# A change to a kernel

A Trainium2 kernel in Tile. Each change is traced through the code before it is run; then its result is given, and at the end why.

## The inputs

From the reference program:

~~~python
kernel_name = 'mk_adj_resnorm_d4_adj_512_c2cbe0'
~~~

The reference program's inputs, by name, type and shape:

~~~text
x: float32 [128, 128, 512]
adj: float32 [128, 128]
L0_gnn_weight: float32 [512, 512]
L0_gnn_bias: float32 [512]
L1_gnn_W: float32 [512, 512]
L1_gnn_a: float32 [1024, 1]
L1_gnn_beta: float32 [1]
L2_gnn_b: float32 [128]
L3_gnn_w_qkv: float32 [512, 1536]
L3_gnn_w_proj: float32 [512, 512]
L3_gnn_b_proj: float32 [512]
L3_gnn_ln_gamma: float32 [512]
L3_gnn_ln_beta: float32 [512]
~~~

## The kernel

This version passes the check below.

~~~python
from contextlib import ExitStack
import concourse.bass as bass
import concourse.tile as tile
from concourse import mybir
from concourse._compat import with_exitstack
from concourse.masks import make_identity
F32 = mybir.dt.float32
AF = mybir.ActivationFunctionType
ALU = mybir.AluOpType
AX = mybir.AxisListType
PSUM = bass.MemoryType.PSUM
ENG = mybir.EngineType
P = 128
D = 512
K = D // P
G = 2
H = 8
HD = D // H
S = 32
Q = P // S
ALPHA = 0.2
EPS = 1e-5
MASKED = -1e30
BUFS = {
    "tr": 3, "mm": 5,
    "x": 16, "yT": 4, "z": 2, "e": 2, "et": 1, "eT": 2, "ex": 2, "xT": 2, "v": 6, "qkT": 3,
    "pr": 2, "pt": 1, "xt": 2, "prT": 2, "oT": 2, "o": 2,
}
TAIL = 8
LATER = 12
MARGIN = 1.0
LAND, ROW_LAND = 2.0, 0.0053
class Event:
    def __init__(self, count=1):
        self.left, self.at, self.chains = count, 0.0, []
class Plan:
    def __init__(self):
        self.free, self.requests = {}, []
        self.slots = {name: [0.0] * n for name, n in BUFS.items()}
        self.next = dict.fromkeys(BUFS, 0)
        self.now = 0.0
    def use(self, engine, work, take=None, late=0.05, urgent=False, follow=False):
        names = take if callable(take) else lambda: (take,) if take else ()
        return engine, work, names, late, 0 if follow else 1 if urgent else 2
    def start(self, chain, rank):
        self.step({"chain": chain, "rank": rank, "ready": self.now}, None)
    def done(self, event, late=0.0):
        event.left -= 1
        event.at = max(event.at, self.now + late)
        if not event.left:
            for r in event.chains:
                r["ready"] = max(r["ready"], event.at)
                self.step(r, None)
    def give(self, slot):
        name, i = slot
        self.slots[name][i] = self.now
    def step(self, r, value):
        for want in iter(lambda: r["chain"].send(value), None):
            if not isinstance(want, Event):
                r["want"] = want
                self.requests.append(r)
                return
            if want.left:
                want.chains.append(r)
                return
            r["ready"], value = max(r["ready"], want.at), None
    def at(self, r):
        engine, _, take, _, order = r["want"]
        early = min(MARGIN, r["ready"] / 20) if engine == "PE" and order else 0.0
        t = max(r["ready"] + early, self.free.get(engine, 0.0))
        names = take()
        for n, name in enumerate(names):
            i = (self.next[name] + names[:n].count(name)) % BUFS[name]
            t = max(t, self.slots[name][i])
        return t
    def run(self):
        while self.requests:
            t, _, _, n = min(
                (self.at(r), r["want"][4], r["rank"], n) for n, r in enumerate(self.requests)
            )
            assert t < float("inf"), "the chains wait for each other"
            r = self.requests.pop(n)
            engine, work, take, late, _ = r["want"]
            self.free[engine] = t + work
            self.now = r["ready"] = t + work + late
            got = []
            for name in take():
                i = self.next[name]
                self.slots[name][i] = float("inf")
                self.next[name] = (i + 1) % BUFS[name]
                got.append((name, i))
            self.step(r, got[0] if len(got) == 1 else got)
@with_exitstack
def gnn_stack_kernel(
    ctx: ExitStack,
    tc: tile.TileContext,
    x: bass.AP,
    adj: bass.AP,
    w0: bass.AP,
    bias0: bass.AP,
    w1: bass.AP,
    a: bass.AP,
    beta1: bass.AP,
    b2: bass.AP,
    w_qkv: bass.AP,
    w_proj: bass.AP,
    b_proj: bass.AP,
    gamma: bass.AP,
    beta3: bass.AP,
    out: bass.AP,
):
    nc = tc.nc
    NB = x.shape[0]
    dram = ctx.enter_context(tc.tile_pool(name="dram", bufs=4, space=bass.MemoryType.DRAM))
    const = ctx.enter_context(tc.tile_pool(name="const", bufs=1))
    work = ctx.enter_context(tc.tile_pool(name="work", bufs=2))
    small = ctx.enter_context(tc.tile_pool(name="small", bufs=12))
    one = ctx.enter_context(tc.tile_pool(name="one", bufs=1))
    ps = ctx.enter_context(tc.tile_pool(name="ps", bufs=1, space=PSUM))
    plan = Plan()
    use, give, done = plan.use, plan.give, plan.done
    def buf(shape, name):
        return work.tile(shape, F32, name=name, bufs=BUFS[name])
    def bank(shape, name):
        return ps.tile(shape, F32, name=name, bufs=BUFS[name])
    def rows(src, n):
        return bass.AP(tensor=src.tensor, offset=src.offset, ap=[[0, P], [1, n]])
    def mean_rstd(src):
        yield use("DVE", 1.03)
        st = small.tile([P, 6], F32, name="st")
        nc.vector.bn_stats(st, src)
        mv = small.tile([P, 2], F32, name="mv")
        nc.vector.bn_aggr(mv, st)
        ve = small.tile([P, 1], F32, name="ve")
        nc.vector.tensor_scalar(ve, mv[:, 1:2], EPS, None, op0=ALU.add)
        yield use("POOL", 0.65, late=0.1, urgent=True)
        rstd = small.tile([P, 1], F32, name="rstd")
        nc.gpsimd.tensor_tensor(rstd, ve, neghalf, op=ALU.pow)
        return mv, rstd
    def layernorm_act(xb):
        mv, rstd = yield from mean_rstd(xb)
        yield use("DVE", 0.21)
        nmr = small.tile([P, 1], F32, name="nmr")
        nc.vector.tensor_scalar(nmr, mv[:, 0:1], rstd, -1.0, op0=ALU.mult, op1=ALU.mult)
        yield use("ACT", 0.81)
        nc.scalar.activation(xb, xb, AF.Identity, bias=nmr, scale=rstd)
    def layernorm_dve(xb):
        mv, rstd = yield from mean_rstd(xb)
        yield use("DVE", 0.67)
        nc.vector.tensor_scalar(xb, xb, mv[:, 0:1], rstd, op0=ALU.subtract, op1=ALU.mult)
    def pool_add(dst, other, event, after=None):
        if after:
            yield after
        yield use("POOL", 1.4)
        nc.gpsimd.tensor_tensor(dst, dst, other, op=ALU.add)
        done(event)
    def product(lhs, rhs):
        p = bank([P, D], "mm")
        for k in range(K):
            nc.tensor.matmul(p, lhs(k), rhs(k), start=(k == 0), stop=(k == K - 1))
        return p
    def mixed(xb, nodes):
        b0, b1 = yield use("PE", 0.91, lambda: ("tr", "yT"), late=0.2)
        p = bank([P, K, P], "tr")
        for k in range(K):
            nc.tensor.matmul(p[:, k, :], xb[:, k * P : (k + 1) * P], nodes, start=True, stop=True)
        yield use("ACT", 0.6, urgent=True)
        yT = buf([P, K, P], "yT")
        nc.scalar.copy(yT, p)
        give(b0)
        return yT, b1
    def to_rows(turned, scratch):
        nc.sync.dma_start(scratch, turned)
    def from_rows(dst, scratch):
        nc.sync.dma_start(dst, scratch.rearrange("(a r) c f -> (r c) a f", a=Q))
    ident = const.tile([P, P], F32, name="ident")
    make_identity(nc, ident)
    neghalf = const.tile([P, 1], F32, name="neghalf")
    nc.gpsimd.memset(neghalf, -0.5)
    adj_sb = const.tile([P, P], F32, name="adj_sb")
    adjT = const.tile([P, P], F32, name="adjT")
    adj_cols = const.tile([P, Q, S], F32, name="adj_cols")
    ident_cols = const.tile([P, Q, S], F32, name="ident_cols")
    maskb = const.tile([P, P], F32, name="maskb")
    beta_id = const.tile([P, P], F32, name="beta_id")
    wa_rows = const.tile([P, 2, D], F32, name="wa_rows")
    beta1_sb = const.tile([P, 1], F32, name="beta1_sb")
    b2_sb = const.tile([P, 1], F32, name="b2_sb")
    w0_sb = const.tile([P, K, D], F32, name="w0_sb")
    w1_sb = const.tile([P, K, D], F32, name="w1_sb")
    wqkv_sb = const.tile([P, K, 3 * D], F32, name="wqkv_sb")
    wproj_sb = const.tile([P, K, D], F32, name="wproj_sb")
    bias0_sb = const.tile([P, D], F32, name="bias0_sb")
    bproj_sb = const.tile([P, D], F32, name="bproj_sb")
    gamma_sb = const.tile([P, D], F32, name="gamma_sb")
    beta3_sb = const.tile([P, D], F32, name="beta3_sb")
    xs, x_slot = {}, {}
    loaded = [Event() for _ in range(NB)]
    adj_in, adj_ready, bias0_in, w1_in = (Event() for _ in range(4))
    w0_chunk = [Event() for _ in range(K)]
    scalars_in, w3_in, wa_ready = (Event() for _ in range(3))
    queue = [LAND]
    def landing(event, rows_of_2k):
        queue[0] = max(queue[0], plan.now + LAND) + rows_of_2k * ROW_LAND
        done(event, queue[0] - plan.now)
    def load(i):
        x_slot[i] = yield use("SP", 0.5, "x")
        xs[i] = buf([P, D], "x")
        nc.sync.dma_start(xs[i], x[i])
        landing(loaded[i], P)
    def matrix(dst, src):
        nc.sync.dma_start(dst, src.rearrange("(k p) o -> p k o", p=P))
    def loads():
        yield use("SP", 0.4)
        nc.sync.dma_start(adj_sb, adj)
        landing(adj_in, P // 4)
        yield from load(0)
        for k in range(K):
            yield use("SP", 0.4)
            nc.sync.dma_start(w0_sb[:, k, :], w0[k * P : (k + 1) * P])
            landing(w0_chunk[k], P)
        yield from load(1)
        yield use("SP", 0.4)
        nc.sync.dma_start(bias0_sb, rows(bias0, D))
        landing(bias0_in, P)
        for i in range(2, 4):
            yield from load(i)
        slot = yield use("SP", 1.0, "pr")
        matrix(w1_sb, w1)
        a_sb = buf([P, H, P], "pr").rearrange("p (s k) f -> p s (k f)", s=2)
        nc.sync.dma_start(a_sb, rows(a, 2 * D).rearrange("p (s f) -> p s f", s=2))
        landing(w1_in, (K + 2) * P)
        plan.start(logit_rows(a_sb, slot), 0)
        for i in range(4, 8):
            yield from load(i)
        yield use("SP", 1.0)
        nc.sync.dma_start(beta1_sb, rows(beta1, 1))
        nc.sync.dma_start(
            b2_sb, bass.AP(tensor=b2.tensor, offset=b2.offset, ap=[[1, P], [1, 1]])
        )
        landing(scalars_in, 2 * P)
        for i in range(8, 12):
            yield from load(i)
        yield use("SP", 2.5)
        for q in range(Q):
            nc.sync.dma_start(
                wqkv_sb[q::Q], w_qkv[q * P : (q + 1) * P].rearrange("(k r) o -> r k o", r=S)
            )
        matrix(wproj_sb, w_proj)
        for dst, src in ((bproj_sb, b_proj), (gamma_sb, gamma), (beta3_sb, beta3)):
            nc.sync.dma_start(dst, rows(src, D))
        landing(w3_in, (4 * K + 3) * P)
        for i in range(12, NB):
            yield from load(i)
    def adjacency():
        b0 = yield use("PE", 2.5, "tr")
        p = bank([P, K, P], "tr")
        for i in range(12):
            nc.tensor.transpose(p[:, i % K, :], ident, ident)
        give(b0)
        yield adj_in
        b0 = yield use("PE", 0.3, "tr", late=0.2, urgent=True)
        p = bank([P, K, P], "tr")
        nc.tensor.transpose(p[:, 0, :], adj_sb, ident)
        yield use("DVE", 0.3)
        nc.vector.tensor_copy(adjT, p[:, 0, :])
        give(b0)
        done(adj_ready)
        yield scalars_in
        yield use("DVE", 1.2)
        nc.vector.tensor_copy(adj_cols, adj_sb.rearrange("p (r c) -> p c r", c=Q))
        nc.vector.tensor_copy(ident_cols, ident.rearrange("p (r c) -> p c r", c=Q))
        nc.vector.tensor_scalar(
            maskb, adj_cols.rearrange("p c r -> p (c r)"), 0.0, MASKED,
            op0=ALU.is_equal, op1=ALU.mult,
        )
        nc.vector.tensor_scalar(
            beta_id, ident_cols.rearrange("p c r -> p (c r)"), beta1_sb, None, op0=ALU.mult
        )
    def logit_rows(a_sb, slot):
        yield w1_in
        wa = const.tile([P, K, 2], F32, name="wa")
        for s in range(2):
            for k in range(K):
                yield use("DVE", 0.8)
                scr = one.tile([P, D], F32, name="scr")
                nc.vector.scalar_tensor_tensor(
                    scr, w1_sb[:, k, :], 1.0, a_sb[:, s, :], op0=ALU.mult, op1=ALU.mult,
                    accum_out=wa[:, k, s : s + 1],
                )
        give(slot)
        for s in range(2):
            b0 = yield use("PE", 0.5, "tr", late=0.2, urgent=True)
            p = bank([P, K, P], "tr")
            for k in range(K):
                nc.tensor.transpose(p[:, k, :], wa[:, k, s : s + 1].to_broadcast([P, P]), ident)
            yield use("DVE", 0.7, urgent=True)
            nc.vector.tensor_copy(wa_rows[:, s, :], p.rearrange("p k f -> p (k f)"))
            give(b0)
        done(wa_ready)
    class Group:
        def __init__(self):
            self.s = small.tile([P, G, 2], F32, name="s")
            self.logits = [Event(2) for _ in range(G // 2)]
            self.attention = [Event() for _ in range(G // 2)]
            self.turned, self.qk = Event(G), Event(K)
            self.rows, self.attended = ([Event() for _ in range(G)] for _ in range(2))
            self.scored = [Event() for _ in range(G)]
            self.heads, self.o, self.prT, self.sc = {}, {}, [], {}
            self.eT, self.xT, self.qkT, self.slot, self.left = {}, None, None, {}, {}
        def read(self, name, of):
            self.left[name] = self.left.get(name, of) - 1
            if not self.left[name]:
                give(self.slot[name])
    groups = {}
    def group(g):
        if g not in groups:
            groups[g] = Group()
            for h in range(G // 2):
                plan.start(attention1(groups[g], h), g * G + 2 * h - (8 if g * G >= NB - 8 else 0))
            for n in range(K):
                plan.start(query_key(groups[g], n // 2 * 2 + K * (n % 2)), g * G + n / K - (8 if g * G >= NB - 8 else 0))
            rank = g * G - (8 if g * G >= NB - 8 else 0)
            if g * G < NB - TAIL:
                plan.start(tiled(groups[g], groups.get(g - 1)), rank)
            else:
                for b in range(G):
                    plan.start(tiled(groups[g], None, (b,)), rank)
            if g * G >= NB - TAIL - G:
                for bs in ((0, 1),) if g * G < NB - G else ((0,), (1,)):
                    plan.start(attend(groups[g], bs), rank)
        return groups[g]
    def attention1(gr, h):
        yield gr.logits[h]
        yield scalars_in
        s = gr.s
        yield use("DVE", 0.2)
        st = small.tile([P, 2, Q, S // Q], F32, name="s2")
        nc.vector.transpose(
            st.rearrange("p i c u -> p i u c"),
            s[:, 2 * h : 2 * h + 2, 1:2, None].to_broadcast([P, 2, S // Q, Q]),
        )
        row = dram.tile([2 * Q, Q, S // Q], F32, name="s_d")
        yield use("SP", 0.5, late=2.0)
        nc.sync.dma_start(
            row.rearrange("j a u -> a j u"), st[::S].rearrange("p i c u -> p (i c) u")
        )
        bz = yield use("SP", 0.5, "z", late=2.2)
        z = buf([P, 2, P], "z")
        nc.sync.dma_start(
            z, row.rearrange("j a u -> (j a u)")[None, :].to_broadcast([P, 2 * P]).rearrange(
                "p (i f) -> p i f", i=2
            ),
        )
        be = yield use("DVE", 2.1, "e", urgent=True)
        nc.vector.tensor_tensor(
            z, z, s[:, 2 * h : 2 * h + 2, 0:1].to_broadcast([P, 2, P]), op=ALU.add
        )
        e = buf([P, 2, P], "e")
        nc.vector.scalar_tensor_tensor(e, z, ALPHA, z, op0=ALU.mult, op1=ALU.max)
        give(bz)
        nc.vector.tensor_tensor(
            e, e, adj_cols.rearrange("p c r -> p (c r)")[:, None, :].to_broadcast([P, 2, P]),
            op=ALU.mult,
        )
        nmx = small.tile([P, 2], F32, name="nmx")
        nc.vector.tensor_reduce(nmx, e, axis=AX.X, op=ALU.max, negate=True)
        yield use("ACT", 1.2)
        sums = small.tile([P, 2], F32, name="sums")
        for i in range(2):
            nc.scalar.activation(
                e[:, i, :], e[:, i, :], AF.Exp, bias=nmx[:, i : i + 1],
                accum_out=sums[:, i : i + 1],
            )
        bt = yield use("DVE", 1.5, "et")
        rs = small.tile([P, 2], F32, name="rs")
        nc.vector.reciprocal(rs, sums)
        et = buf([P, Q, 2, S], "et")
        for i in range(2):
            nc.vector.scalar_tensor_tensor(
                e[:, i, :], e[:, i, :], rs[:, i : i + 1], beta_id, op0=ALU.mult, op1=ALU.add
            )
            nc.vector.transpose(et[:, :, i, :], e[:, i, :].rearrange("p (c r) -> p c r", c=Q))
        give(be)
        scratch = dram.tile([P, Q, 2 * S], F32, name="e_d")
        yield use("SP", 0.5, late=2.0)
        to_rows(et.rearrange("p c i s -> p c (i s)"), scratch)
        give(bt)
        gr.slot[h] = yield use("SP", 0.5, "eT", late=2.6)
        eT = buf([P, Q, 2 * S], "eT")
        from_rows(eT, scratch)
        gr.eT[h] = eT.rearrange("p a (i s) -> p i a s", i=2)
        done(gr.attention[h])
    def query_key(gr, c):
        yield gr.turned
        yield w3_in
        got = yield use("PE", 3.46, lambda: ("mm",) if gr.qkT else ("mm", "qkT"), late=0.2)
        if gr.qkT is None:
            bp, gr.slot["qkT"] = got
            gr.qkT = buf([P, 2 * K, G * P], "qkT")
        else:
            bp = got
        p = bank([P, 2, G * P], "mm")
        for j in range(2):
            for k in range(K):
                nc.tensor.matmul(
                    p[:, j, :], wqkv_sb[:, k, (c + j) * P : (c + j + 1) * P], gr.xT[:, k, :],
                    start=(k == 0), stop=(k == K - 1),
                )
        gr.read("xT", G + K)
        yield use("ACT" if c < K else "DVE", 0.69, urgent=True)
        dst = gr.qkT[:, c : c + 2, :]
        if c < K:
            nc.scalar.mul(dst, p, HD**-0.5)
        else:
            nc.vector.tensor_copy(
                dst.rearrange("p j (b c r) -> p (j b) c r", b=G, c=Q),
                p.rearrange("p j (b r c) -> p (j b) c r", b=G, c=Q),
            )
        give(bp)
        done(gr.qk)
    def tiled(gr, before, bs=range(G)):
        yield gr.qk
        if before:
            for b in range(G):
                yield before.rows[b]
        n = len(bs)
        got = yield use(
            "PE", 0.25 + 0.88 * n + (0.88 * G + 0.15 if before else 0),
            lambda: ("mm", "mm", "pr") * n + ("tr", "oT") * (G if before else 0),
            late=0.0, urgent=True,
        )
        for b in bs:
            ps_b = [bank([P, K, P], "mm") for _ in range(2)]
            nodes = slice(b * P, (b + 1) * P)
            for c in range(K):
                for j in range(2):
                    rws = slice(j * HD, (j + 1) * HD)
                    nc.tensor.matmul(
                        ps_b[j][:, c, :], gr.qkT[rws, c, nodes], gr.qkT[rws, K + c, nodes],
                        start=True, stop=True,
                    )
            gr.read("qkT", G)
            gr.sc[b] = ps_b, got[:3]
            got = got[3:]
        if before:
            attends(before, range(G), got)
        for k, b in enumerate(bs):
            done(gr.scored[b], 0.15 - 0.88 * (n - 1 - k) - (0.88 * G + 0.3 if before else 0.15))
    def attend(gr, bs):
        for b in bs:
            yield gr.rows[b]
        slots = yield use(
            "PE", 0.25 + 0.88 * len(bs), lambda: ("tr", "oT") * len(bs), late=0.0, urgent=True
        )
        attends(gr, bs, slots)
    def attends(gr, bs, slots):
        for n, b in enumerate(bs):
            valued, prT, bt = gr.heads.pop(b)
            p = bank([P, K, P], "tr")
            for c in range(K):
                for j in range(2):
                    nc.tensor.matmul(
                        p[j * HD : (j + 1) * HD, c, :],
                        valued.v[:, (2 * c + j) * HD : (2 * c + j + 1) * HD],
                        prT[:, j * K + c], start=True, stop=True,
                    )
            give(bt)
            give(valued.slot)
            gr.o[b] = p, slots[2 * n], slots[2 * n + 1]
        for b in bs:
            done(gr.attended[b], 0.2)
    def values(i, gr, event):
        b = i % G
        yield gr.turned
        bp = yield use("PE", 3.46, "mm", late=0.2)
        p = product(
            lambda k: gr.xT[:, k, b * P : (b + 1) * P], lambda k: wqkv_sb[:, k, 2 * D :]
        )
        bv = yield use("ACT", 0.6, "v", urgent=True)
        event.v = buf([P, D], "v")
        nc.scalar.copy(event.v, p)
        give(bp)
        gr.read("xT", G + K)
        event.slot = bv
        done(event)
    def features(xt, bt, gr, b):
        scratch = dram.tile([P, Q, P], F32, name="x_d", bufs=8)
        yield use("SP", 0.5, late=2.3)
        to_rows(xt, scratch)
        give(bt)
        got = yield use("SP", 2.0, lambda: () if gr.xT else ("xT",), late=5.0)
        if gr.xT is None:
            gr.slot["xT"] = got
            gr.xT = buf([P, K, G * P], "xT")
        for a in range(Q):
            at = b * P + a * S
            nc.sync.dma_start(
                gr.xT[:, :, at : at + S],
                scratch[a * S : (a + 1) * S].rearrange("r q (k s) -> (r q) k s", k=K),
            )
        done(gr.turned)
    def batch(i):
        g, b = divmod(i, G)
        h = b // 2
        yield loaded[i]
        gr, xb = group(g), xs[i]
        yield adj_ready
        yT, by = yield from mixed(xb, adjT)
        biased = Event()
        plan.start(pool_add(xb, bias0_sb, biased, bias0_in), i)
        yield w0_chunk[1]
        bp = yield use("PE", 3.46, "mm", late=0.2)
        p = product(lambda k: yT[:, k, :], lambda k: w0_sb[:, k, :])
        give(by)
        yield biased
        yield use("DVE", 0.69, urgent=True)
        nc.vector.tensor_tensor(xb, p, xb, op=ALU.add)
        give(bp)
        yield from layernorm_act(xb)
        yield wa_ready
        yield use("DVE", 1.7)
        for j in range(2):
            scr = one.tile([P, D], F32, name="scr")
            nc.vector.scalar_tensor_tensor(
                scr, xb, 1.0, wa_rows[:, j, :], op0=ALU.mult, op1=ALU.mult,
                accum_out=gr.s[:, b, j : j + 1],
            )
        done(gr.logits[h])
        yield gr.attention[h]
        yT, by = yield from mixed(xb, gr.eT[h][:, b % 2])
        gr.read(h, 2)
        bp = yield use("PE", 3.46, "mm", late=0.2)
        p = product(lambda k: yT[:, k, :], lambda k: w1_sb[:, k, :])
        give(by)
        be = yield use("ACT", 0.6, "ex", urgent=True)
        ex = buf([P, D], "ex")
        nc.scalar.activation(ex, p, AF.Exp)
        yield use("DVE", 0.69, urgent=True)
        nc.vector.scalar_tensor_tensor(xb, p, 0.0, xb, op0=ALU.max, op1=ALU.add)
        give(bp)
        yield use("DVE", 0.8)
        nc.vector.scalar_tensor_tensor(xb, ex, 1.0, xb, op0=ALU.min, op1=ALU.add)
        give(be)
        yield from layernorm_act(xb)
        bp = yield use("PE", 0.88, "mm", late=0.2, urgent=True)
        p = bank([P, D], "mm")
        nc.tensor.matmul(p, adjT, xb, start=True, stop=True)
        yield use("DVE", 0.69, urgent=True)
        mx = small.tile([P, 1], F32, name="mx")
        nc.vector.tensor_reduce(mx, p, axis=AX.X, op=ALU.max)
        give(bp)
        yield use("DVE", 0.21)
        nc.vector.tensor_scalar(mx, mx, b2_sb, 0.0, op0=ALU.add, op1=ALU.max)
        yield use("ACT", 0.81)
        nc.scalar.activation(xb, xb, AF.Identity, bias=mx)
        yield from layernorm_dve(xb)
        bt = yield use("DVE", 0.71, "xt")
        xt = buf([P, Q, P], "xt")
        nc.vector.transpose(xt.rearrange("p q f -> p (q f)"), xb)
        plan.start(features(xt, bt, gr, b), i)
        biased = Event()
        plan.start(pool_add(xb, beta3_sb, biased), i)
        valued = Event()
        plan.start(values(i, gr, valued), i + LATER)
        yield gr.scored[b]
        sc, slots = gr.sc.pop(b)
        bpr = slots[2]
        for j in range(2):
            yield use("DVE", 0.69, urgent=True)
            pr = pr if j else buf([P, H, P], "pr")
            nc.vector.tensor_tensor(
                pr[:, j * K : (j + 1) * K], sc[j], maskb[:, None, :].to_broadcast([P, K, P]),
                op=ALU.add,
            )
            give(slots[j])
        yield use("DVE", 1.22)
        nmx = small.tile([P, H], F32, name="nmx3")
        nc.vector.tensor_reduce(nmx, pr, axis=AX.X, op=ALU.max, negate=True)
        sums = small.tile([P, H], F32, name="sums3")
        for j in range(H):
            yield use("ACT", 0.58)
            nc.scalar.activation(
                pr[:, j, :], pr[:, j, :], AF.Exp, bias=nmx[:, j : j + 1],
                accum_out=sums[:, j : j + 1],
            )
        yield use("DVE", 1.5)
        rs = small.tile([P, H], F32, name="rs3")
        nc.vector.reciprocal(rs, sums)
        nc.vector.tensor_tensor(pr, pr, rs[:, :, None].to_broadcast([P, H, P]), op=ALU.mult)
        bt = yield use("DVE", 1.24, "pt")
        pt = buf([P, Q, H, S], "pt")
        nc.vector.transpose(
            pt.rearrange("p c h s -> p h c s"), pr.rearrange("p h (c r) -> p h c r", c=Q)
        )
        give(bpr)
        scratch = dram.tile([P, Q, H * S], F32, name="p_d", bufs=8)
        yield use("SP", 0.5, late=2.8)
        to_rows(pt.rearrange("p c h s -> p c (h s)"), scratch)
        give(bt)
        got = yield use("SP", 0.5, lambda: () if gr.prT else ("prT",) * G, late=4.0)
        gr.prT = gr.prT or got
        bt = gr.prT.pop()
        prT = buf([P, Q, H * S], "prT")
        from_rows(prT, scratch)
        prT = prT.rearrange("p a (h s) -> p h a s", h=H)
        yield valued
        gr.heads[b] = valued, prT, bt
        done(gr.rows[b])
        yield gr.attended[b]
        p, ba, bo = gr.o.pop(b)
        yield use("ACT", 0.6, urgent=True)
        oT = buf([P, K, P], "oT")
        nc.scalar.copy(oT, p)
        give(ba)
        bp = yield use("PE", 3.46, "mm", late=0.2)
        p = product(lambda k: oT[:, k, :], lambda k: wproj_sb[:, k, :])
        give(bo)
        bo = yield use("DVE", 0.69, "o", urgent=True)
        o = buf([P, D], "o")
        nc.vector.tensor_tensor(o, p, bproj_sb, op=ALU.add)
        give(bp)
        yield biased
        added = Event()
        plan.start(pool_add(xb, o, added), i)
        mv, rstd = yield from mean_rstd(o)
        yield added
        yield use("DVE", 1.9)
        t1 = one.tile([P, D], F32, name="t1")
        nc.vector.scalar_tensor_tensor(
            t1, o, mv[:, 0:1], gamma_sb, op0=ALU.subtract, op1=ALU.mult
        )
        nc.vector.scalar_tensor_tensor(xb, t1, rstd, xb, op0=ALU.mult, op1=ALU.add)
        give(bo)
        yield from layernorm_dve(xb)
        yield use("SP", 0.5, late=3.0)
        nc.sync.dma_start(out[i], xb)
        give(x_slot[i])
    with tc.manual_schedule(
        engines={ENG.PE, ENG.DVE, ENG.Activation, ENG.Pool, ENG.SP}
    ):
        plan.start(loads(), 0)
        plan.start(adjacency(), 0)
        for i in range(NB):
            plan.start(batch(i), i if i < NB - 8 else i - 8)
        plan.run()
_INS = [
    "x", "adj", "L0_gnn_weight", "L0_gnn_bias", "L1_gnn_W", "L1_gnn_a", "L1_gnn_beta", "L2_gnn_b",
    "L3_gnn_w_qkv", "L3_gnn_w_proj", "L3_gnn_b_proj", "L3_gnn_ln_gamma", "L3_gnn_ln_beta",
]
def kernel(**inputs):
    import numpy as np
    import concourse.bacc as bacc
    from concourse.bass_utils import run_bass_kernel_spmd
    nc = bacc.Bacc("TRN2", target_bir_lowering=False, num_devices=1)
    arrays, args = {}, []
    for name in _INS:
        arr = np.ascontiguousarray(inputs[name])
        arrays[f"in_{name}"] = arr
        args.append(
            nc.dram_tensor(f"in_{name}", arr.shape, mybir.dt.from_np(arr.dtype), kind="ExternalInput").ap()
        )
    res = nc.dram_tensor("out_0", inputs["x"].shape, F32, kind="ExternalOutput").ap()
    with tile.TileContext(nc) as tc:
        gnn_stack_kernel(tc, *args, res)
    r = run_bass_kernel_spmd(nc, [arrays], core_ids=[0])
    return r.results[0]["out_0"]
~~~

## The check

Each version is built for the chip and then run in the instruction-level simulator with its race detector on. The run must end, and the outputs must be finite and agree with the reference within bounds. A version can fail by a data race, a semaphore race, a deadlock, NaN or inf, wrong values, a read of memory that it has not written, or a refusal by the build. The simulator fills memory that was never written with NaN and refuses most reads of bytes that still belong to an earlier tile. Tile gives a tile its slot at its first write; tiles of one tag take their slots in the order in which the code first writes them, while other ready work may be reordered; a deadlock over slots is found when the kernel is built.

## Change 1, to the kernel above

~~~diff
--- before.py
+++ after.py
@@ -26,6 +26,7 @@
     "x": 16, "yT": 4, "z": 2, "e": 2, "et": 1, "eT": 2, "ex": 2, "xT": 2, "v": 6, "qkT": 3,
     "pr": 2, "pt": 1, "xt": 2, "prT": 2, "oT": 2, "o": 2,
 }
+AHEAD = 8
 TAIL = 8
 LATER = 12
 MARGIN = 1.0
@@ -129,14 +130,32 @@
         yield use("DVE", 1.03)
         st = small.tile([P, 6], F32, name="st")
         nc.vector.bn_stats(st, src)
+        mv, ve = mean_var(st)
+        return mv, (yield from root(ve))
+    def mean_var(st):
         mv = small.tile([P, 2], F32, name="mv")
         nc.vector.bn_aggr(mv, st)
         ve = small.tile([P, 1], F32, name="ve")
         nc.vector.tensor_scalar(ve, mv[:, 1:2], EPS, None, op0=ALU.add)
-        yield use("POOL", 0.65, late=0.1, urgent=True)
+        return mv, ve
+    def root(ve, follow=False):
+        yield use("POOL", 0.65, late=0.1, urgent=True, follow=follow)
         rstd = small.tile([P, 1], F32, name="rstd")
         nc.gpsimd.tensor_tensor(rstd, ve, neghalf, op=ALU.pow)
-        return mv, rstd
+        return rstd
+    def mean_rstd_act(src, total):
+        yield use("DVE", 0.15, follow=True)
+        nm = small.tile([P, 1], F32, name="nm")
+        nc.vector.tensor_scalar(nm, total, -1.0 / D, None, op0=ALU.mult)
+        b = yield use("ACT", 1.0, "yT")
+        square = buf([P, D], "yT")
+        var = small.tile([P, 1], F32, name="var")
+        nc.scalar.activation(square, src, AF.Square, bias=nm, accum_out=var)
+        give(b)
+        yield use("DVE", 0.15, follow=True)
+        ve = small.tile([P, 1], F32, name="ve")
+        nc.vector.tensor_scalar(ve, var, 1.0 / D, EPS, op0=ALU.mult, op1=ALU.add)
+        return nm, (yield from root(ve))
     def layernorm_act(xb):
         mv, rstd = yield from mean_rstd(xb)
         yield use("DVE", 0.21)
@@ -159,14 +178,20 @@
         for k in range(K):
             nc.tensor.matmul(p, lhs(k), rhs(k), start=(k == 0), stop=(k == K - 1))
         return p
-    def mixed(xb, nodes):
+    def mixed(xb, nodes, first=False):
         b0, b1 = yield use("PE", 0.91, lambda: ("tr", "yT"), late=0.2)
         p = bank([P, K, P], "tr")
         for k in range(K):
             nc.tensor.matmul(p[:, k, :], xb[:, k * P : (k + 1) * P], nodes, start=True, stop=True)
-        yield use("ACT", 0.6, urgent=True)
         yT = buf([P, K, P], "yT")
-        nc.scalar.copy(yT, p)
+        if first:
+            yield use("DVE", 0.35, late=0.0)
+            nc.vector.tensor_copy(yT[:, : K // 2], p[:, : K // 2])
+            yield use("ACT", 0.05, urgent=True)
+            nc.scalar.copy(yT[:, K // 2 :], p[:, K // 2 :])
+        else:
+            yield use("ACT", 0.6, urgent=True)
+            nc.scalar.copy(yT, p)
         give(b0)
         return yT, b1
     def to_rows(turned, scratch):
@@ -203,10 +228,10 @@
     def landing(event, rows_of_2k):
         queue[0] = max(queue[0], plan.now + LAND) + rows_of_2k * ROW_LAND
         done(event, queue[0] - plan.now)
-    def load(i):
-        x_slot[i] = yield use("SP", 0.5, "x")
+    def load(i, engine="SP", queue=nc.sync):
+        x_slot[i] = yield use(engine, 0.5, "x")
         xs[i] = buf([P, D], "x")
-        nc.sync.dma_start(xs[i], x[i])
+        queue.dma_start(xs[i], x[i])
         landing(loaded[i], P)
     def matrix(dst, src):
         nc.sync.dma_start(dst, src.rearrange("(k p) o -> p k o", p=P))
@@ -214,7 +239,7 @@
         yield use("SP", 0.4)
         nc.sync.dma_start(adj_sb, adj)
         landing(adj_in, P // 4)
-        yield from load(0)
+        yield from load(0, "ACT", nc.scalar)
         for k in range(K):
             yield use("SP", 0.4)
             nc.sync.dma_start(w0_sb[:, k, :], w0[k * P : (k + 1) * P])
@@ -253,10 +278,12 @@
         for i in range(12, NB):
             yield from load(i)
     def adjacency():
-        b0 = yield use("PE", 2.5, "tr")
+        yield use("DVE", 0.1)
+        nc.vector.memset(maskb, 0.0)
+        b0 = yield use("PE", 2.0, "tr")
         p = bank([P, K, P], "tr")
-        for i in range(12):
-            nc.tensor.transpose(p[:, i % K, :], ident, ident)
+        for i in range(9):
+            nc.tensor.matmul(p[:, i % K, :], maskb, maskb, start=True, stop=True)
         give(b0)
         yield adj_in
         b0 = yield use("PE", 0.3, "tr", late=0.2, urgent=True)
@@ -317,10 +344,10 @@
         if g not in groups:
             groups[g] = Group()
             for h in range(G // 2):
-                plan.start(attention1(groups[g], h), g * G + 2 * h - (8 if g * G >= NB - 8 else 0))
+                plan.start(attention1(groups[g], h), g * G + 2 * h - (AHEAD if g * G >= NB - AHEAD else 0))
             for n in range(K):
-                plan.start(query_key(groups[g], n // 2 * 2 + K * (n % 2)), g * G + n / K - (8 if g * G >= NB - 8 else 0))
-            rank = g * G - (8 if g * G >= NB - 8 else 0)
+                plan.start(query_key(groups[g], n // 2 * 2 + K * (n % 2)), g * G + n / K - (AHEAD if g * G >= NB - AHEAD else 0))
+            rank = g * G - (AHEAD if g * G >= NB - AHEAD else 0)
             if g * G < NB - TAIL:
                 plan.start(tiled(groups[g], groups.get(g - 1)), rank)
             else:
@@ -506,7 +533,7 @@
         yield loaded[i]
         gr, xb = group(g), xs[i]
         yield adj_ready
-        yT, by = yield from mixed(xb, adjT)
+        yT, by = yield from mixed(xb, adjT, i == 0)
         biased = Event()
         plan.start(pool_add(xb, bias0_sb, biased, bias0_in), i)
         yield w0_chunk[1]
@@ -613,16 +640,23 @@
         oT = buf([P, K, P], "oT")
         nc.scalar.copy(oT, p)
         give(ba)
+        yield from (last if i == NB - 1 else late if i >= NB - 4 else usual)(
+            i, xb, oT, bo, biased
+        )
+    def add_rows(xb, o, biased, i):
+        yield biased
+        added = Event()
+        plan.start(pool_add(xb, o, added), i)
+        return added
+    def usual(i, xb, oT, b_oT, biased):
         bp = yield use("PE", 3.46, "mm", late=0.2)
         p = product(lambda k: oT[:, k, :], lambda k: wproj_sb[:, k, :])
-        give(bo)
+        give(b_oT)
         bo = yield use("DVE", 0.69, "o", urgent=True)
         o = buf([P, D], "o")
         nc.vector.tensor_tensor(o, p, bproj_sb, op=ALU.add)
         give(bp)
-        yield biased
-        added = Event()
-        plan.start(pool_add(xb, o, added), i)
+        added = yield from add_rows(xb, o, biased, i)
         mv, rstd = yield from mean_rstd(o)
         yield added
         yield use("DVE", 1.9)
@@ -636,13 +670,106 @@
         yield use("SP", 0.5, late=3.0)
         nc.sync.dma_start(out[i], xb)
         give(x_slot[i])
+    def late(i, xb, oT, b_oT, biased):
+        bp = yield use("PE", 3.46, "mm", late=0.2)
+        p = product(lambda k: oT[:, k, :], lambda k: wproj_sb[:, k, :])
+        give(b_oT)
+        bo = yield use("DVE", 0.77, "o", urgent=True)
+        o = buf([P, D], "o")
+        total = small.tile([P, 2], F32, name="total")
+        nc.vector.scalar_tensor_tensor(
+            o, p, 1.0, bproj_sb, op0=ALU.mult, op1=ALU.add, accum_out=total[:, 0:1]
+        )
+        give(bp)
+        added = yield from add_rows(xb, o, biased, i)
+        nm, rstd = yield from mean_rstd_act(o, total[:, 0:1])
+        yield use("DVE", 0.78)
+        t1 = one.tile([P, D], F32, name="t1")
+        nc.vector.scalar_tensor_tensor(t1, o, nm, gamma_sb, op0=ALU.add, op1=ALU.mult)
+        give(bo)
+        yield added
+        yield use("DVE", 0.9)
+        nc.vector.scalar_tensor_tensor(
+            xb, t1, rstd, xb, op0=ALU.mult, op1=ALU.add, accum_out=total[:, 1:2]
+        )
+        nm, rstd = yield from mean_rstd_act(xb, total[:, 1:2])
+        yield use("DVE", 0.21, follow=True)
+        nmr = small.tile([P, 1], F32, name="nmr")
+        nc.vector.tensor_scalar(nmr, nm, rstd, None, op0=ALU.mult)
+        yield use("ACT", 0.81)
+        nc.scalar.activation(xb, xb, AF.Identity, bias=nmr, scale=rstd)
+        yield use("SP", 0.5, late=3.0)
+        nc.sync.dma_start(out[i], xb)
+        give(x_slot[i])
+    def last(i, xb, oT, b_oT, biased):
+        halves = [slice(h * D // 2, (h + 1) * D // 2) for h in range(2)]
+        bp = yield use("PE", 1.73, "mm", late=0.2)
+        p = bank([P, D], "mm")
+        bo = None
+        st = small.tile([P, 2, 6], F32, name="st2")
+        done_half = [Event() for _ in halves]
+        def half(h):
+            for k in range(K):
+                nc.tensor.matmul(
+                    p[:, halves[h]], oT[:, k, :], wproj_sb[:, k, halves[h]],
+                    start=(k == 0), stop=(k == K - 1),
+                )
+        half(0)
+        done(done_half[0])
+        def second():
+            yield use("PE", 1.73, late=0.2, follow=True)
+            half(1)
+            give(b_oT)
+            done(done_half[1], 0.2)
+        plan.start(second(), i)
+        o = None
+        for h in range(2):
+            yield done_half[h]
+            got = yield use("DVE", 0.8, lambda: () if o else ("o",), late=0.0, follow=True)
+            if o is None:
+                bo, o = got, buf([P, D], "o")
+            nc.vector.tensor_tensor(o[:, halves[h]], p[:, halves[h]], bproj_sb[:, halves[h]], op=ALU.add)
+            nc.vector.bn_stats(st[:, h], o[:, halves[h]])
+        give(bp)
+        added = yield from add_rows(xb, o, biased, i)
+        yield use("DVE", 0.35, late=0.0, follow=True)
+        mv, ve = mean_var(st)
+        rooted, rstd = Event(), []
+        def scale():
+            rstd.append((yield from root(ve, follow=True)))
+            done(rooted)
+        plan.start(scale(), i)
+        yield use("DVE", 0.76, late=0.0, follow=True)
+        t1 = one.tile([P, D], F32, name="t1")
+        nc.vector.scalar_tensor_tensor(
+            t1, o, mv[:, 0:1], gamma_sb, op0=ALU.subtract, op1=ALU.mult
+        )
+        yield rooted
+        yield added
+        yield use("DVE", 1.8, late=0.0, follow=True)
+        nc.vector.scalar_tensor_tensor(xb, t1, rstd.pop(), xb, op0=ALU.mult, op1=ALU.add)
+        give(bo)
+        st = small.tile([P, 6], F32, name="st")
+        nc.vector.bn_stats(st, xb)
+        mv, ve = mean_var(st)
+        rstd = yield from root(ve, follow=True)
+        for h in range(2):
+            yield use("DVE", 0.3, late=0.0, follow=True)
+            nc.vector.tensor_scalar(
+                xb[:, halves[h]], xb[:, halves[h]], mv[:, 0:1], rstd,
+                op0=ALU.subtract, op1=ALU.mult,
+            )
+            plan.start(store_half(i, xb, halves[h]), i)
+    def store_half(i, xb, columns):
+        yield use("SP", 0.5)
+        nc.sync.dma_start(out[i, :, columns], xb[:, columns])
     with tc.manual_schedule(
         engines={ENG.PE, ENG.DVE, ENG.Activation, ENG.Pool, ENG.SP}
     ):
         plan.start(loads(), 0)
         plan.start(adjacency(), 0)
         for i in range(NB):
-            plan.start(batch(i), i if i < NB - 8 else i - 8)
+            plan.start(batch(i), i if i < NB - AHEAD else i - AHEAD)
         plan.run()
 _INS = [
     "x", "adj", "L0_gnn_weight", "L0_gnn_bias", "L1_gnn_W", "L1_gnn_a", "L1_gnn_beta", "L2_gnn_b",
~~~

### Trace

**Step 1. The hunks.**
- `AHEAD = 8` names an old literal; ranks and batch order use it.
- `mean_rstd` is split into `mean_var` and `root`. `mean_rstd_act` is new, with small tags `nm` and `var` and a `yT` slot.
- `mixed` creates `yT` before the evacuation yield. With `first`, DVE copies half and ACT the other.
- `load` takes an engine and a queue; `load(0)` goes to `nc.scalar`.
- `adjacency` clears `maskb` and warms PE with 9 matmuls on it.
- The batch tail becomes `usual`, `late` (NB-4 to NB-2) or `last` (NB-1), touching `mm`, `o`, `t1`, `total`, `st2` and `xb`.
- `store_half` stores half of the columns.

**Step 2. AHEAD and the split statistics.** `i - AHEAD` is still `i - 8`. `return mv, (yield from root(ve))` emits bn_stats, bn_aggr, the add and the power in their old order. Nothing changes here.

**Step 3. `mixed`.** For i = 0, DVE writes `yT[:, :2]` from `p[:, :2]`, then ACT writes `yT[:, 2:]` from `p[:, 2:]`. All four chunks are covered before `product` reads k = 0..3. Can the two reads of one `tr` bank collide? The Trainium skill's PSUM page says that reads against reads in one bank and quadrant collide, but Tile serializes two engines on one bank of a tensor. The early `buf` call takes no slot, since the first write takes it.

**Step 4. `load`.** Does the parameter `queue` hide the list `queue = [LAND]`? Only inside `load`; `landing` still sees the list. A plain DMA from ACT is HWDGE, and the DMA page puts plain copies there. The first `mixed` reads `xs[0]` through Tile's dependency.

**Step 5. Warm-up.** `nc.vector.memset(maskb, 0.0)` precedes the matmuls that read it, so no unwritten bytes reach PE. Trips i = 0, 4 and 8 write chunk 0, each with `start=True`; nobody reads `p`. The later write of `maskb` waits for those reads as an ordinary write after read on a tracked tile. Both operands are fp32 in SBUF, and the output chunk lies in one bank.

**Step 6. Arithmetic of `mean_rstd_act` and `late`.** `total[:, 0:1]` is the row sum of `o = p*1 + bproj`. Then `nm = -sum/512`, `var` = the sum of (src + nm)², and `ve = var/512 + EPS`. Next `t1 = (o + nm)*gamma` and `xb = t1*rstd + xb` after `yield added`, accumulating column 1. Finally `nmr = nm*rstd`, and Identity gives `xb*rstd + nm*rstd`. This equals the old formula. The accumulator output with `op1=ALU.mult` already served as a sum in `logit_rows`; with `op1=ALU.add` the code uses it as the row sum too, and the Trainium skill does not give that instruction's accumulate rule.

`square` is [P, 512] fp32 = 2048 bytes, the same as the other `yT` tiles. It is taken, written and given in one step. `total` needs three tiles of 12.

**Step 7. `give(bo)` in `late` before `yield added`.** The POOL add may still have to read `o`. Could a later `o` overwrite it? Tile's release depends on every accessor, so the new write would wait for POOL. That POOL add needs only `xb` and the `o` already written, so this wait alone makes no cycle.

**Step 8. `last`, PE and DVE.** `half(0)` writes columns 0–255 for k = 0..3; `half(1)` writes 256–511. The second `start` clears the bank's bits, but half 0 is complete by then and its data stays. DVE reading half 0 against PE writing half 1 is one bank, which Tile serializes. For h = 0 the lambda sees `o` as None and takes `o`; for h = 1 it takes nothing. Truth-testing a tile is the form that `if gr.xT` already uses. `give(bp)` follows both reads, and `b_oT` is given after half 1. Two 6-value records over 256 columns each feed `bn_aggr` with equal counts.

`scale` binds the first `ve` when it starts, before `ve` is reassigned, and `rstd.pop()` comes after `rooted`. The two stores cover columns 0–255 and 256–511. The x slot of NB-1 is not given back, but no load follows it.

**Step 9. `t1`, one buffer.** `usual` writes and reads `t1` inside one DVE step. `late` writes it, then has `yield added` and `yield use("DVE", 0.9)` before the read. `last` also yields between write and read. `Plan` has no slot entry for `t1`. Can another batch emit its write in that gap? If so, DVE would hold the new write ahead of the read that frees the slot, a deadlock at build.

Pairs of tails pass through 3.46 of PE product each. Take NB-2's product ending at 0: `o` near 1.0, centred variance and root by about 3.2, `t1` written 3.2–4.0, read about 4.05–4.95. If NB-1's product follows with no gap, its second DVE half may start at 4.0 with `follow`. Its 0.35 and 0.76 steps have `late=0.0` and order 0, so they would precede NB-2's read. In that arrangement the cycle closes.

**Step 10. Does that spacing occur?** NB-2 and NB-1 have separate `attend` chains, each waiting on its own `rows[b]`. Before that, each batch needs about 5.3 of DVE softmax and transpose work (0.69·2 + 1.22 + 1.5 + 1.24) and 4.6 of ACT exponentials. With about 5.3 between them, NB-1's second half starts near 5.8, after NB-2's read at 4.95.

NB-4 and NB-3 share one `attend`, but their products keep them 3.46 apart and both follow the same path. Their write-to-read gap is about 0.1 unless POOL is late with the add. That add is requested more than one unit before the root. A `usual` tail starting 3.46 after a `late` one reaches `t1` near 6.5. The exact schedule depends on NB.

**Step 11. Small tags.** `nm`, `var`, `rstd` and `ve` live for a few steps, and each tag has 12 slots. No batch holds more than one or two, and only the last batches overlap in the new paths.

**Step 12. Weighing.** Values, operands and initialization all close. The one open risk is a deadlock over `t1`; the estimated spacing avoids it with a margin of under one unit. The riskiest new access is the read of `t1` after the yields. Under the estimate it is closed by the per-batch wait `yield gr.rows[b]` in `attend`, which separates the last two tails. The forecast is a pass, with deadlock as the likeliest alternative.

Verdict before the run: it passes the check (chance of passing: 70 in 100).

### Result

The version deadlocked.

~~~text
DeadlockException: Deadlock detected!
Tile t1_25309 (needed by I-25310, InstTensorScalarPtr from kernel.py::744) is waiting for a slot of tag 't1' (without tag= or offset=, a tile's tag is its name) of pool 'one' (bufs=1); all of that tag's slots are held by t1_25299.
If the tiles on a line above must be live at the same time, raise bufs= for their tag or give some of them another tag.
  line 791, in kernel: with tile.TileContext(nc) as tc:
~~~

## Trying a fix

Step 9 found it: line 744, counted back from 791, is the `t1` write in `last`. I-25310 wants the only slot while t1_25299, likely NB-2's in `late`, is unread. `Plan` must book `t1`; the one-buffer booking costs no memory. `late` also gives `bo` early.

~~~diff
--- before.py
+++ after.py
@@ -25,5 +25,5 @@
     "tr": 3, "mm": 5,
     "x": 16, "yT": 4, "z": 2, "e": 2, "et": 1, "eT": 2, "ex": 2, "xT": 2, "v": 6, "qkT": 3,
-    "pr": 2, "pt": 1, "xt": 2, "prT": 2, "oT": 2, "o": 2,
+    "pr": 2, "pt": 1, "xt": 2, "prT": 2, "oT": 2, "o": 2, "t1": 1,
 }
 AHEAD = 8
@@ -660,6 +660,6 @@
         mv, rstd = yield from mean_rstd(o)
         yield added
-        yield use("DVE", 1.9)
-        t1 = one.tile([P, D], F32, name="t1")
+        b_t1 = yield use("DVE", 1.9, "t1")
+        t1 = buf([P, D], "t1")
         nc.vector.scalar_tensor_tensor(
             t1, o, mv[:, 0:1], gamma_sb, op0=ALU.subtract, op1=ALU.mult
@@ -667,4 +667,5 @@
         nc.vector.scalar_tensor_tensor(xb, t1, rstd, xb, op0=ALU.mult, op1=ALU.add)
         give(bo)
+        give(b_t1)
         yield from layernorm_dve(xb)
         yield use("SP", 0.5, late=3.0)
@@ -684,13 +685,14 @@
         added = yield from add_rows(xb, o, biased, i)
         nm, rstd = yield from mean_rstd_act(o, total[:, 0:1])
-        yield use("DVE", 0.78)
-        t1 = one.tile([P, D], F32, name="t1")
+        b_t1 = yield use("DVE", 0.78, "t1")
+        t1 = buf([P, D], "t1")
         nc.vector.scalar_tensor_tensor(t1, o, nm, gamma_sb, op0=ALU.add, op1=ALU.mult)
+        yield added
         give(bo)
-        yield added
         yield use("DVE", 0.9)
         nc.vector.scalar_tensor_tensor(
             xb, t1, rstd, xb, op0=ALU.mult, op1=ALU.add, accum_out=total[:, 1:2]
         )
+        give(b_t1)
         nm, rstd = yield from mean_rstd_act(xb, total[:, 1:2])
         yield use("DVE", 0.21, follow=True)
@@ -740,6 +742,6 @@
             done(rooted)
         plan.start(scale(), i)
-        yield use("DVE", 0.76, late=0.0, follow=True)
-        t1 = one.tile([P, D], F32, name="t1")
+        b_t1 = yield use("DVE", 0.76, "t1", late=0.0, follow=True)
+        t1 = buf([P, D], "t1")
         nc.vector.scalar_tensor_tensor(
             t1, o, mv[:, 0:1], gamma_sb, op0=ALU.subtract, op1=ALU.mult
@@ -749,4 +751,5 @@
         yield use("DVE", 1.8, late=0.0, follow=True)
         nc.vector.scalar_tensor_tensor(xb, t1, rstd.pop(), xb, op0=ALU.mult, op1=ALU.add)
+        give(b_t1)
         give(bo)
         st = small.tile([P, 6], F32, name="st")
~~~

The plan now emits no new `t1` write before the last read of the previous one, in all three tails. A holder waits only for its POOL add and root, which need no `t1`, so the booking closes no cycle. The buffer moves from `one` to `work` at the same 2048 bytes. The order of the last batches shifts, and a second fault in `last` or in the `yT` bookings may have been hidden; a pass is still likelier. Chance of passing: 84 in 100.

The patched version passed the check.

The run confirms that the build completes and the results hold once `Plan` books `t1` in all three tails; the patched version was not run on a chip. The patch cures the fault. It gives up any overlap of two live `t1` tiles, which one buffer never allowed. Neither the moved `give(bo)` in `late` nor the booking in `usual` is proven necessary.

## Why change 1 failed

In the batch tail before the change, the write and the only read of `t1` stood in one step after `yield use("DVE", 1.9)`, so no other chain could emit DVE work between them. That protected a tile that `Plan` did not book.

The deciding rule comes from the message and the planner code. A write to a tag whose slots are all held waits for a release, and under `tc.manual_schedule` the read that brings the release must not stand behind that write on the same engine. Beyond its own ready time and its engine, `Plan.at` delays a DVE writer only for slots of the tags that its request names from `BUFS`.

On a chip. The build stops while the instructions are being ordered, so no program exists and nothing reaches a chip.

The trace in hindsight. Step 9 found the cycle and its lines; step 10 closed it wrongly. It assumed that "With about 5.3 between them" NB-1 follows NB-2, by summing one batch's softmax work as if each batch ran it alone and in sequence. The chains interleave on DVE and ACT, and no printed line imposes such a distance: `yield gr.rows[b]` waits for a batch's own rows and keeps no gap from another batch. Step 12 called that wait the closing line, which it is not.

Step 10 also took the gap in `late` as "about 0.1 unless POOL is late", but the gap also includes any other DVE work that the planner chooses, since `use("DVE", 0.9)` has the ordinary order 2, behind every urgent or `follow` request that could start at the same time.

What showed it beforehand: `one` has `bufs=1`, `t1` is missing from `BUFS`, and there are yields between write and read. Step 9 already listed these; a safety that rests on estimated times should have stayed open.

To carry over. When a change to a hand-planned schedule puts a yield between the write and the last read of a single-buffer tile, check that the planner itself counts that tile's slot; estimated timings do not keep another chain out of the gap.
